# A change to a kernel

A Trainium2 kernel in raw Bass. Each change is traced through the code before it is run; then its result is given, and at the end why.

## The inputs

From the reference program:

~~~python
kernel_name = 'mk_conv_attn_hybrid_d2_conv_nhwc768_r4_8cf580'
~~~

The reference program's inputs, by name, type and shape:

~~~text
x: float32 [4, 16, 16, 192]
L0_conv_in_proj_w: float32 [192, 192]
L0_conv_conv_w: float32 [96, 1, 3, 3]
L0_conv_conv_b: float32 [96]
L0_conv_x_proj_w: float32 [4, 44, 96]
L0_conv_dt_projs_w: float32 [4, 96, 12]
L0_conv_dt_projs_b: float32 [4, 96]
L0_conv_A_logs: float32 [384, 16]
L0_conv_Ds: float32 [384]
L0_conv_out_norm_g: float32 [96]
L0_conv_out_norm_b: float32 [96]
L0_conv_out_proj_w: float32 [192, 96]
L1_attn_w_qkv: float32 [576, 192]
L1_attn_b_qkv: float32 [576]
L1_attn_w_proj: float32 [192, 192]
L1_attn_b_proj: float32 [192]
L1_attn_projection: float32 [64, 16]
L1_ffn_Wq: float32 [192, 192]
L1_ffn_bq: float32 [192]
L1_ffn_Wk: float32 [192, 192]
L1_ffn_bk: float32 [192]
L1_ffn_Wv: float32 [192, 192]
L1_ffn_bv: float32 [192]
L1_ffn_Wr: float32 [192, 12]
L1_ffn_br: float32 [12]
L1_ffn_Wo: float32 [192, 192]
L1_ffn_bo: float32 [192]
L1_ffn_ln_g: float32 [192]
L1_ffn_ln_b: float32 [192]
~~~

## The kernel

This version passes the check below. Parts that the changes do not touch are left out, as marked.

~~~python
from contextlib import ExitStack
import concourse.bass as bass
from concourse import mybir
F32 = mybir.dt.float32
BF16 = mybir.dt.bfloat16
ALU = mybir.AluOpType
ACT = mybir.ActivationFunctionType
AX_X = mybir.AxisListType.X
P = 128
IMAGES, SIDE, CH = 4, 16, 192
L = SIDE * SIDE
HALVES = 2
IMG = IMAGES // HALVES
TOK = IMG * L
TILES = TOK // P
CK = CH // 2
DI, NS, RANK, DIRS = 96, 16, 12, 4
GRP = P // NS
UNITS = DI // GRP
CHUNK = 32
CHUNKS = DI // CHUNK
PER_CHUNK = CHUNK // GRP
XROWS = RANK + 2 * NS
GN_SIZE = CH // 32
HEADS, HD, FEAT, TOPK = 12, 16, 64, 6
HPC = CK // HD
PAIRS = HEADS // 2
KERNEL_EPS = 0.001
PER_ROUND = TOPK // 2
RING = 3
SLOTS = 3
STATE_SLOTS = 4
Y_LAG = 3
SOFTPLUS_LINEAR = 40.0
SERIES_BELOW = 0.0025
LAG = 1
PRE_RAW, PRE_CLIP, PRE_EXP, PRE_SERIES, PRE_LN = -1, 0, 1, 2, 2
PRE_MAX, PRE_MAX_SERIES, PRE_INP = 3, 4, 4
PRE_HI, PRE_REST, PRE_MID, PRE_LO = (5, 5), (6, 7), (7, 8), (8, 8)
LOG_MAX = 82.0
CONST2 = 3 + 1 + HPC + TOPK
ONES = 9
BEHIND = (0, 0, 0, 6)
FIRST_STEP = 4
ADD_Y = 3
ACC_ROWS = IMG * (SIDE + 2) - 2
SCANS = HALVES * DIRS
SLOT_COUNT = SCANS * UNITS
FINAL_RING = 8
ATTN_STEPS = (["yT", "yn", "gT", "o", "tn", "tT", "q0", "q1", "q2", "kv00", "kv01", "kv10", "kv11", "cx", "at", "aT",
               "p", "un", "hT", "lg", "cr"])
HEAD_STEPS = ["s0", "t0", "s1", "w0", "t1", "w1"]
FFN_STEPS = ["wqk", "wv", "fq", "fk", "fv"] + HEAD_STEPS + ["fo", "rn"]
WEIGHT_STEPS = (["w_out", "w_pbd"] + [f"w_qk{i}{rc}{c}" for i in range(2) for rc in range(2) for c in range(2)]
                + ["w_v", "w_proj", "w_f0", "w_f1", "w_f2"])
PE_COST = {"q0": 2.4, "q1": 2.4, "q2": 2.4, "kv00": 2.3, "kv01": 2.3, "kv10": 2.3, "kv11": 2.3, "cx": 3, "at": 3.5, "wqk": 2,
           "wv": 2, "fq": 2.4, "fk": 1.6, "fv": 2, "o": 3, "p": 3, "lg": 4, "s0": 2.5, "s1": 2.5, "t0": 2.5, "t1": 2.5}
PE_COST_ELSE = 1.5
PE_ROOM = 4.0
FRONT_BESIDE = ((1, "xh"), (8, "conv0"), (16, "conv1"), (19, "silu"), (21, "z"))
WEIGHTS_FIRST = 14
UNITS_AFTER = {step: 1 for step in ("q0", "q1", "q2", "kv00", "kv01", "kv10", "wqk", "wv", "fq", "fk")}
UNITS_AFTER_ELSE = 2
NO_PRODUCT = {"yn", "tn", "un", "rn", "conv0", "conv1", "silu"}
def side_work():
    beside = [[] for _ in range(SLOT_COUNT)]
    for at, step in FRONT_BESIDE:
        beside[at].append((step, 1))
    for i, step in enumerate(WEIGHT_STEPS):
        beside[WEIGHTS_FIRST + 2 * i].append((step, 0))
    steps = ATTN_STEPS + FFN_STEPS
    done, ready = [0, 0], [DIRS * UNITS + FIRST_STEP, DIRS * UNITS + FIRST_STEP + 1]
    for u in range(DIRS * UNITS, SLOT_COUNT):
        held = 0.0
        for n in (0, 1):
            if ready[n] > u or done[n] >= (len(steps) if n == 0 else done[0]):
                continue
            step = steps[done[n]]
            if step in HEAD_STEPS and n % IMG:
                continue
            if held and held + PE_COST.get(step, PE_COST_ELSE) > PE_ROOM:
                continue
            held += PE_COST.get(step, PE_COST_ELSE)
            beside[u].append((step, n))
            done[n] += 1
            ready[n] = u + UNITS_AFTER.get(step, UNITS_AFTER_ELSE)
    at = {step: i for i, step in enumerate(steps)}
    done += [0, 0]
    rest = []
    while min(done) < len(steps):
        for n in range(IMAGES):
            if done[n] == len(steps) or (n and done[n - 1] < min(len(steps), done[n] + 1 + BEHIND[n])):
                continue
            if n >= IMG and (done[n] == at["tT"] and done[n - IMG] <= at["fv"] or done[n] == at["un"] and done[n - IMG] <= at["fo"]):
                continue
            rest.append((steps[done[n]], n))
            done[n] += 1
    return beside, rest
def products(step, n):
    if step in NO_PRODUCT:
        return []
    if step in WEIGHT_STEPS:
        return [step]
    if step in HEAD_STEPS:
        heads = range(int(step[1]), TOPK, 2)
        return {"s": [f"s{n}{j}" for j in heads], "t": [f"pt{n}{j}" for j in heads], "w": [f"pv{n}"] * (step == "w0")}[step[0]]
    return [f"{step}_{n}"]
def preparing(u, at):
    n = (u - at) // UNITS + 1
    if u == 0 and at < 0:
        return 1
    return n if (u - at) % UNITS == 0 and 1 <= n < SCANS and (at >= 0 or n > 1) else None
def ring_plan():
    beside, rest = side_work()
    names = ["w_in", "gm0", "w_xp", "w_dt", "gv0", "w_alog", "xh0_0", "xh1_0", "w_fold", "gm1", "z_0", "gv1", "d0"]
    for u in range(SLOT_COUNT):
        if preparing(u, PRE_RAW):
            names.append(f"d{preparing(u, PRE_RAW)}")
        for item in beside[u]:
            names += products(*item)
    early = len(names)
    for item in rest:
        names += products(*item)
    plan, held = {}, [0] * FINAL_RING
    for i, name in enumerate(names):
        at = i % RING if i < early else (i - early) % FINAL_RING
        plan[name] = (i, at, held[at])
        held[at] += 1
    return plan
def hybrid_kernel(nc, x, in_proj_w, conv_w, conv_b, x_proj_w, dt_w, dt_b, A_logs, Ds, norm_g, norm_b, out_proj_w,
                  w_qkv, b_qkv, w_proj, b_proj, projection, Wq, bq, Wk, bk, Wv, bv, Wr, br, Wo, bo, ln_g, ln_b, out):
    ring = ring_plan()
    x_d = x.rearrange("b h w c -> (b h w) c").rearrange("(t p) c -> p t c", p=P)
    out_d = out.rearrange("b h w c -> (b h w) c").rearrange("(t p) c -> p t c", p=P)
    with ExitStack() as ctx:
        ctx.enter_context(nc.allow_non_contiguous_dma(reason="small parameter vectors"))
        def sb(name, shape, dt=F32):
            return ctx.enter_context(nc.sbuf_tensor(name, shape, dt))
        def shared(name, *tenants):
            def words(shape, dt):
                n = 1
                for d in shape[1:]:
                    n *= d
                return n * (2 if dt == BF16 else 4) // 4
            room = sb(name, [P, max(sum(words(*t) for t in tenant) for tenant in tenants)])
            views = []
            for tenant in tenants:
                at = 0
                for shape, dt in tenant:
                    ap = room[0:shape[0], at:at + words(shape, dt)]
                    at += words(shape, dt)
                    if dt == BF16:
                        ap = ap.bitcast(BF16)
                    dims = "abcde"[:len(shape) - 1]
                    if len(dims) > 1:
                        ap = ap.rearrange(f"p ({' '.join(dims)}) -> p {' '.join(dims)}",
                                          **{d: shape[1 + i] for i, d in enumerate(dims)})
                    views.append(ap)
            return views
        def sem(name):
            return ctx.enter_context(nc.semaphore(name))
        step_bc = [ctx.enter_context(nc.psum_tensor(f"step_bc{i}", [P, TOK], F32)) for i in range(2)]
        inp_bc = [ctx.enter_context(nc.psum_tensor(f"inp_bc{i}", [P, TOK], F32)) for i in range(2)]
        y_acc = ctx.enter_context(nc.psum_tensor("y_acc", [P, TOK], F32))
        banks = [ctx.enter_context(nc.psum_tensor(f"ring{i}", [P, TOK], F32)) for i in range(RING)]
        banks += step_bc + inp_bc + [y_acc]
        def bank(name):
            return banks[ring[name][1]]
        x_tok = sb("x_tok", [P, HALVES * TILES, CH])
        cw = sb("cw", [DI, 9])
        cb = sb("cb", [DI, 2])
        dtb = sb("dtb", [DI, DIRS])
        dsk = sb("dsk", [DI, DIRS])
        gb = sb("gb", [P, 3, CH])
        proj = sb("proj", [FEAT, HD])
        wr = sb("wr", [CK + 1, 2, HEADS])
        wo = sb("wo", [CK, 2, CH])
        ident = sb("ident", [P, P])
        avg6 = sb("avg6", [CK, CK])
        band = sb("band", [P, 2 * DI - GRP])
        spread = sb("spread", [DI, PER_CHUNK, P], BF16)
        dmatch = sb("dmatch", [CK, HD])
        tri = sb("tri", [1, HEADS, HEADS])
        slot_no = sb("slot_no", [CK, TOPK])
        neg_half = sb("neg_half", [P, 8])
        a_log = sb("a_log", [P, DIRS * UNITS])
        a_neg = sb("a_neg", [P, DIRS * UNITS])
        outT = sb("outT", [DI, CH])
        dsum = sb("dsum", [DI, 1])
        qw = sb("qw", [CK + 1, 2, HEADS * FEAT])
        kvw = sb("kvw", [CK + 1, 2, 2, HPC * FEAT + CK])
        pjT = sb("pjT", [CK + 1, 2, CH])
        fT = sb("fT", [CK, 3, 2, CH + 1])
        qkvw, pjw, fw, kp = shared("room_a", [([CK, 6, CH + 1], F32), ([CK, 2, CH + 1], F32), ([CK, 3, 2, CH], F32)],
                                   [([P, TILES, HEADS * FEAT], F32)])
        xnT, irep, prep, pmask, qp = shared(
            "room_b", [([CK, 2, HALVES * TOK], F32), ([FEAT, HPC, FEAT], F32), ([FEAT, HPC, HD], F32), ([CK, HPC, FEAT], F32)],
            [([P, PAIRS, TOK], F32)])
        valr = sb("valr", [1, IMG, 3 * HEADS, HD])
        acc, opw, hn = shared("room_e", [([DI, ACC_ROWS, SIDE], F32), ([CK, 2, DI], F32)], [([P, TILES, CH], F32)])
        inT, dtT, yn, gt, eq = shared("room_f", [([CK, 2, CH], F32), ([RANK, DIRS, DI], F32)],
                                      [([P, TILES, DI], F32), ([1, HEADS, HEADS], F32), ([1, HEADS, HEADS], F32)])
        inw, xpw, dtw, alog, ze, tn = shared("room_h", [([DI, 2, CH], F32), ([XROWS, DIRS, DI], F32), ([DI, DIRS, RANK], F32),
                                                        ([DIRS * UNITS, P], F32)], [([P, TILES, DI], F32)],
                                             [([P, TILES, CH], F32)])
        sg, gT = shared("room_i", [([DI, TOK], F32)], [([DI, TOK], F32)])
        stack, prob1, probT1 = shared("room_s", [([DI, 2, CHUNKS, 2 * TOK], BF16)],
                                      [([P, PER_ROUND, 2, L], F32), ([P, PER_ROUND, 2, L], F32)])
        prob = [sb("prob0", [P, PER_ROUND, 2, L]), prob1]
        probT = [sb("probT0", [P, PER_ROUND, 2, L]), probT1]
        fq = [sb("fq0", [CK, 2, L])]
        fk = [sb(f"fk{i}", [CK, L]) for i in range(IMG)]
        fv = [sb(f"fv{i}", [P, 2, TOPK, 2 * HD]) for i in range(IMG)]
        wsv = [sb(f"wsv{i}", [CK + 1, 2, CK]) for i in range(IMG)]
        wos = [sb(f"wos{i}", [CK + 1, CH]) for i in range(IMG)]
        xpad, wsel1 = shared("room_w", [([DI, IMG, SIDE + 2, SIDE + 2], F32)], [([CK + 1, 2, 3, CK], F32)])
        wsel = [sb("wsel0", [CK + 1, 2, 3, CK]), wsel1]
        pbd, cT0 = shared("room_j", [([CK, HPC * FEAT], F32)], [([CK + 1, L], F32)])
        cT = [cT0, sb("cT1", [CK + 1, L])]
        b_rep = sb("b_rep", [P, 2, TOK])
        c_rep = sb("c_rep", [P, 2, TOK])
        pre_w = sb("pre_w", [DI, DIRS, DI + 2 * NS])
        bc = sb("bc", [P, TOK])
        spl = sb("spl", [DI, TOK])
        spe = sb("spe", [DI, TOK])
        sps = sb("sps", [DI, TOK])
        step2 = sb("step2", [DI, 2, TOK])
        hi = sb("hi", [DI, 2, TOK], BF16)
        mid = sb("mid", [DI, 2, TOK], BF16)
        lo = sb("lo", [DI, 2, TOK], BF16)
        sel_m = sb("sel_m", [CK, IMG, 2, TOPK, HD])
        sel_u = sb("sel_u", [CK, IMG, 2, TOPK, HD])
        (xs_room,) = shared("room_g", [([P, HALVES, DIRS, TOK], F32)])
        xs = xs_room[0:DI]
        later = xs_room[:, 0, 1:DIRS, :].rearrange("p k t -> p (k t)")
        fq.append(xs_room[0:CK, 0, 0, :].rearrange("p (c l) -> p c l", c=2))
        n = TILES * CH
        ao = later[:, 0:n].rearrange("p (t c) -> p t c", t=TILES)
        res = later[:, n:2 * n].rearrange("p (t c) -> p t c", t=TILES)
        conv_out = [acc[:, b * (SIDE + 2):b * (SIDE + 2) + SIDE, :].rearrange("p y x -> p (y x)") for b in range(IMG)]
        gst = sb("gst", [CK, 2 * IMAGES, 6])
        gmv = sb("gmv", [CK, 2 * IMAGES, 2])
        gdv = sb("gdv", [CK, 2 * IMAGES])
        gmean = sb("gmean", [CK, 2 * IMAGES])
        gva = sb("gva", [CK, 2 * IMAGES])
        gve = sb("gve", [CK, 2 * IMAGES])
        gsq = sb("gsq", [CK, 2 * IMAGES])
        grs = sb("grs", [CK, 2 * IMAGES])
        gbi = sb("gbi", [CK, 2 * IMAGES])
        z = sb("z", [P, HALVES, TILES, DI])
        decay = sb("decay", [P, SLOTS, IMG, L])
        state = sb("state", [P, STATE_SLOTS, TOK])
        outp = sb("outp", [P, SLOTS, TOK])
        y_sum = sb("y_sum", [DI, TOK])
        mst = sb("mst", [P, 4, TILES, 6])
        mv = sb("mv", [P, 4, TILES, 2])
        rs = sb("rs", [P, 4, TILES])
        tT = sb("tT", [CK + 1, 2, TOK])
        aT = hT = tT
        v1 = sb("v1", [P, TILES, HEADS, HD + 1])
        cbd = sb("cbd", [P, IMG, PAIRS, 2 * (HD + 1)])
        arec = sb("arec", [P, TILES, HEADS])
        rin = sb("rin", [CK + 1, 2, IMG])
        lg = sb("lg", [1, IMG, HEADS])
        rank = sb("rank", [1, IMG, HEADS])
        val = sb("val", [1, IMG, 3, HEADS])
        msum = sb("msum", [1, IMG, HEADS])
        col = sb("col", [CK, 3, 2, IMG])
        hot = sb("hot", [CK, 2, 2, IMG, TOPK])
        nmax = [sb(f"nmax{i}", [P, PER_ROUND, 2]) for i in range(2)]
        nmaxs = [sb(f"nmaxs{i}", [P, PER_ROUND, 2]) for i in range(2)]
        psum_row = [sb(f"psum_row{i}", [P, PER_ROUND, 2]) for i in range(2)]
        prec = [sb(f"prec{i}", [P, PER_ROUND, 2]) for i in range(2)]
        gn_banks = [step_bc[0], step_bc[1], inp_bc[0], inp_bc[1]]
        S = {n: sem("s_" + n) for n in (
            "w_in w_op w_xp w_alog w_small w_gb w_qkv w_proj w_ffn w_wo w_bo zeroed const const2 ones ident filled repl small neg_a "
            "gn_turned gn_stats gn_dev gn_var gn_eps gn_rsqrt gn_bias xn padded z_kept gate_e gate_s conv conv_e xs0 xs "
            "a_exp raw b_there c_there sp_t sp_s sp_l sp_max sp_in sp_exp sp_ln step hi rest mid lo bc_step bc_inp decay drive state outp y_mm y_ev y_part "
            "stat_y agg_y eps_y rsqrt_y norm_y gate stat_t agg_t eps_t rsqrt_t norm_t ctx_lo a_rec att "
            "stat_u agg_u eps_u rsqrt_u norm_u router_in logit_eq rank slot_of vals val_rows hot sel "
            "stat_r agg_r eps_r rsqrt_r norm_r wsel_zero fin"
        ).split()}
        S["outd"] = [sem(f"s_outd{b}") for b in range(IMG)]
        S["stack"] = [sem(f"s_stack{j}") for j in range(CHUNKS)]
        S["x"] = [sem(f"s_x{h}") for h in range(HALVES)]
        for n in ("key", "prob_max", "prob_bias", "prob", "prob_rec", "prob_divided", "weighed"):
            S[n] = [sem(f"s_{n}{i}") for i in range(2)]
        free = [sem(f"s_free{i}") for i in range(FINAL_RING)]
        beside, rest = side_work()
        def fetched(eng, name):
            eng.wait_ge(S["filled"], ring[name][0] + 1)
        def reuse(eng, name):
            _, at, held = ring[name]
            if held:
                eng.wait_ge(free[at], held)
        def taken(eng, name):
            eng.wait_ge(freed(name), ring[name][2] + 1)
        def freed(name):
            return free[ring[name][1]]
        def round_of(n, j):
            return n // IMG * 2 + j % 2, j // 2, n // IMG * TOPK + j % 2 * PER_ROUND + j // 2
        def round_before(n, j):
            return (n, j - 1) if j % 2 else (n - IMG, j + 1) if n >= IMG else None
        def key_count(n, step):
            return 4 * (n // IMG) + 2 * int(step[2]) + int(step[3]) + 1
        block = ctx.enter_context(nc.Block())
        @block.sync
        def _(sp):
            for h in range(HALVES):
                sp.dma_start(x_tok[:, h * TILES:(h + 1) * TILES, :], x_d[:, h * TILES:(h + 1) * TILES, :]).then_inc(S["x"][h], 16)
            sp.dma_start(inw[:], in_proj_w.rearrange("(o p) c -> p o c", p=DI)).then_inc(S["w_in"], 16)
            sp.dma_start(xpw[:], x_proj_w.rearrange("k r c -> r k c")).then_inc(S["w_xp"], 16)
# ... lines 313 to 336 left out
            def repeat(n, at, dst, gone, there):
                if n >= 2:
                    sp.wait_ge(S[gone], UNITS * (n - 1))
                for c in range(GRP):
                    sp.dma_start(dst[c * NS:(c + 1) * NS, n % 2, :], bc[at:at + NS, :]).then_inc(S[there], 16)
            for n in range(SCANS):
                taken(sp, f"d{n}")
                repeat(n, DI, b_rep, "drive", "b_there")
                if n > 0:
                    repeat(n, DI + NS, c_rep, "outp", "c_there")
                if n >= 2:
                    sp.wait_ge(S["bc_inp"], UNITS * (n - 1))
                for j in range(CHUNKS):
                    for part, (src, s) in enumerate(((hi, "hi"), (mid, "mid"), (lo, "lo"))):
                        sp.wait_ge(S[s], 2 * (n + 1))
                        sp.dma_start(stack[CHUNK * part:CHUNK * (part + 1), n % 2, j, :],
                                     src[CHUNK * j:CHUNK * (j + 1), :, :]).then_inc(S["stack"][j], 16)
                    if n == 0 and j == 0:
                        repeat(n, DI + NS, c_rep, "outp", "c_there")
            for n in range(IMAGES):
# ... lines 357 to 362 left out
        def _(pool):
# ... lines 364 to 392 left out
            def inv_sqrt(dst, src, ready, count, done):
                pool.wait_ge(S[ready], count)
                g.tensor_tensor(dst, src, neg_half[0:dst.shape[0], 0:dst.shape[1]], ALU.pow).then_inc(S[done], 1)
# ... lines 396 to 412 left out
            def orders(h):
                pool.wait_ge(S["xs0"], IMG * (h + 1))
                grid = xs[:, h, 0, :].rearrange("p (b y x) -> p b x y", b=IMG, x=SIDE)
                rows = xs[:, h, 0, :].rearrange("p (b l) -> p b l", b=IMG)
                for b in range(IMG):
                    g.tensor_copy(xs[:, h, 1, b * L:(b + 1) * L].rearrange("p (x y) -> p x y", x=SIDE),
                                  grid[:, b, :, :]).then_inc(S["xs"], 1)
                g.tensor_copy(xs[:, h, 2, :].rearrange("p (b l) -> p b l", b=IMG), rows[:, :, ::-1]).then_inc(S["xs"], 1)
                for b in range(IMG):
                    g.tensor_copy(xs[:, h, 3, b * L:(b + 1) * L].rearrange("p (x y) -> p x y", x=SIDE),
                                  grid[:, b, ::-1, ::-1]).then_inc(S["xs"], 1)
            def series(n):
                pool.wait_ge(S["sp_exp"], n + 1)
                pool.wait_ge(S["sp_max"], n)
                g.tensor_scalar(sps[:], spe[:], -0.5, 1.0, ALU.mult, ALU.add).then_inc(S["sp_t"], 1)
                pool.wait_ge(S["sp_t"], n + 1)
                g.tensor_tensor(sps[:], sps[:], spe[:], ALU.mult).then_inc(S["sp_s"], 1)
            def left_of_mid(n, i):
                pool.wait_ge(S["mid"], 2 * n + i + 1)
                g.tensor_tensor(lo[:, i, :], step2[:, i, :], mid[:, i, :], ALU.subtract).then_inc(S["lo"], 1)
            def weigh(u):
                n, g12 = u // UNITS, u % UNITS
                if g12 == 0:
                    pool.wait_ge(S["c_there"], 16 * GRP * (n + 1))
                pool.wait_ge(S["state"], u + 1)
                if u >= SLOTS:
                    pool.wait_ge(S["y_mm"], u - SLOTS + 1)
                g.tensor_tensor(outp[:, u % SLOTS, :], state[:, u % STATE_SLOTS, :], c_rep[:, n % 2, :],
                                ALU.mult).then_inc(S["outp"], 1)
# ... lines 442 to 456 left out
            for u in range(SLOT_COUNT):
                if u > 0:
                    weigh(u - 1)
                if preparing(u, PRE_SERIES):
                    series(preparing(u, PRE_SERIES))
                for i in range(2):
                    if preparing(u, PRE_LO[i]):
                        left_of_mid(preparing(u, PRE_LO[i]), i)
                for item in beside[u - LAG] if u >= LAG else []:
                    side(*item)
            weigh(SLOT_COUNT - 1)
# ... lines 468 to 472 left out
        def _(act):
            a = nc.scalar
            def evac(name, *copies):
                fetched(act, name)
                for dst, src in copies:
                    ins = a.copy(dst, src)
                ins.then_inc(freed(name), 1)
# ... lines 480 to 484 left out
            def group_normed(h, b):
                for c in range(2):
                    s = 4 * h + 2 * c + b
                    a.activation(xnT[:, c, h * TOK + b * L:h * TOK + (b + 1) * L],
                                 gn_banks[2 * h + c][0:CK, b * L:(b + 1) * L],
                                 ACT.Identity, bias=gbi[:, s:s + 1], scale=grs[:, s:s + 1]).then_inc(S["xn"], 1)
# ... lines 491 to 537 left out
            def weights(step):
                if step == "w_out":
                    evac("w_out", (outT[:], bank("w_out")[0:DI, 0:CH]))
                elif step[:4] == "w_qk":
                    i, rc, c = (int(d) for d in step[4:])
                    rows, n = CK + c, HPC * FEAT
                    dst = qw[0:rows, c, rc * n:(rc + 1) * n] if i == 0 else kvw[0:rows, c, rc, 0:n]
                    evac(step, (dst, bank(step)[0:rows, 0:n]))
                elif step in ("w_v", "w_proj"):
                    srcs = bank(step)[:, 0:2 * CH].rearrange("p (c o k) -> p c o k", c=2, o=2)
                    dsts = [kvw[0:CK + c, c, :, HPC * FEAT:] if step == "w_v" else
                            pjT[0:CK + c, c, :].rearrange("p (o k) -> p o k", o=2) for c in range(2)]
                    evac(step, *[(dsts[c], srcs[0:CK + c, c, :, :]) for c in range(2)])
                elif step[:3] == "w_f":
                    evac(step, (fT[:, int(step[3]), :, 0:CH], bank(step)[0:CK, 0:2 * CH].rearrange("p (o k) -> p o k", o=2)))
            def pre_raw(n):
                fetched(act, f"d{n}")
                if n > 0:
                    act.wait_ge(S["lo"], 2 * n)
                a.activation(step2[:, 0, :], bank(f"d{n}")[0:DI, :], ACT.Identity,
                             bias=dtb[:, n % DIRS:n % DIRS + 1]).then_inc(S["raw"], 1)
                if n > 0:
                    act.wait_ge(S["b_there"], 16 * GRP * n)
                    act.wait_ge(S["c_there"], 16 * GRP * n)
                a.copy(bc[DI:, :], bank(f"d{n}")[DI:, :]).then_inc(freed(f"d{n}"), 1)
            def pre_softplus(n):
                act.wait_ge(S["sp_in"], n + 1)
                if n > 0:
                    act.wait_ge(S["sp_s"], n)
                a.activation(spe[:], spl[:], ACT.Exp).then_inc(S["sp_exp"], 1)
                act.wait_ge(S["sp_exp"], n + 1)
                a.activation(spl[:], spe[:], ACT.Ln, bias=1.0).then_inc(S["sp_ln"], 1)
            def pre_hi(n, i):
                act.wait_ge(S["step"] if i else S["sp_max"], n + 1)
                if n > 0:
                    for j in range(CHUNKS):
                        act.wait_ge(S["stack"][j], 16 * 3 * n)
                a.copy(hi[:, i, :], step2[:, i, :]).then_inc(S["hi"], 1)
            def pre_mid(n, i):
                act.wait_ge(S["rest"], 2 * n + i + 1)
                a.copy(mid[:, i, :], step2[:, i, :]).then_inc(S["mid"], 1)
            def expo(u):
                act.wait_ge(S["bc_step"], u + 1)
                if u >= SLOTS:
                    act.wait_ge(S["state"], u - SLOTS + 1)
                at = u % (DIRS * UNITS)
                a.activation(decay[:, u % SLOTS, :, 1:L],
                             step_bc[u % 2][:, :].rearrange("p (b l) -> p b l", b=IMG)[:, :, 1:L],
                             ACT.Exp, scale=a_neg[:, at:at + 1]).then_inc(S["decay"], 1)
            def turned_probs(n, j):
                p, i = n % IMG, j // 2
                if j % 2:
                    fetched(act, f"pv{n}")
                elif n >= IMG:
                    act.wait_ge(S["weighed"][p], n // IMG)
                name = f"pt{n}{j}"
                evac(name, (probT[p][:, i, :, :].rearrange("p a b -> p (a b)"), bank(name)[:, :]))
            def exp_scores(n, j):
                p = n % IMG
                _, i, count = round_of(n, j)
                name = f"s{n}{j}"
                act.wait_ge(S["prob_bias"][p], count + 1)
                before = round_before(n, j)
                if before:
                    fetched(act, "pt%d%d" % before)
                for q in range(2):
                    a.activation(prob[p][:, i, q, :], bank(name)[:, q * L:(q + 1) * L], ACT.Exp,
                                 bias=nmaxs[p][:, i, q:q + 1], scale=HD ** -0.5,
                                 accum_out=psum_row[p][:, i, q:q + 1]).then_inc(S["prob"][p] if q == 0 else freed(name), 1)
            def side(step, n):
                h, b = n // IMG, n % IMG
# ... lines 609 to 617 left out
                elif step in ("tT", "aT"):
                    if step == "tT" and n >= IMG:
                        fetched(act, f"fv_{n - IMG}")
                    evac(name, (tT[0:CK, :, img], bank(name)[0:CK, :].rearrange("p (c l) -> p c l", c=2)))
                elif step == "hT":
                    fetched(act, name)
                    for c in range(2):
                        a.activation(hT[0:CK, c, img], bank(name)[0:CK, c * L:(c + 1) * L], ACT.Copy,
                                     accum_out=rin[0:CK, c, b:b + 1]).then_inc(S["router_in"] if c == 0 else freed(name), 1)
                elif step[:2] == "kv":
                    t, j = 2 * b + int(step[2]), int(step[3])
# ... lines 629 to 652 left out
                elif step in ("fq", "fk"):
                    if step == "fq":
                        evac(name, (fq[p][:].rearrange("p e l -> p (e l)") if b == 0 else fq[p].rearrange("p e l -> p (e l)"),
                                    bank(name)[0:CK, :]))
                    else:
                        evac(name, (fk[p][:], bank(name)[0:CK, 0:L]))
                elif step == "fv":
# ... lines 660 to 678 left out
            for u in range(SLOT_COUNT):
                expo(u)
                if preparing(u, PRE_RAW + LAG):
                    pre_raw(preparing(u, PRE_RAW + LAG))
                if preparing(u, PRE_EXP):
                    pre_softplus(preparing(u, PRE_EXP))
                for i in range(2):
                    if preparing(u, PRE_HI[i]):
                        pre_hi(preparing(u, PRE_HI[i]), i)
                    if preparing(u, PRE_MID[i]):
                        pre_mid(preparing(u, PRE_MID[i]), i)
                for item in beside[u - LAG] if u >= LAG else []:
                    side(*item)
            for item in beside[SLOT_COUNT - LAG]:
# ... lines 693 to 696 left out
        def _(dve):
# ... lines 698 to 702 left out
            def group_stats(h):
                for c in range(2):
                    dve.wait_ge(S["gn_turned"], 2 * h + c + 1)
                    for b in range(IMG):
                        v.bn_stats(gst[:, 4 * h + 2 * c + b, :], gn_banks[2 * h + c][0:CK, b * L:(b + 1) * L]).then_inc(S["gn_stats"], 1)
                dve.wait_ge(S["gn_stats"], 8 * h + 4)
                for s in range(4 * h, 4 * h + 4):
                    v.bn_aggr(gmv[:, s, :], gst[:, s, :]).then_inc(S["gn_stats"], 1)
            def group_scales(h):
# ... lines 712 to 721 left out
                fetched(dve, f"gv{h}")
                v.tensor_scalar(gve[:, four], bank(f"gv{h}")[0:CK, 0:4], 1e-5, None, ALU.add).then_inc(freed(f"gv{h}"), 1)
                taken(dve, f"gv{h}")
                v.tensor_scalar(gmean[:, four], gmean[:, four], -1.0, None, ALU.mult).then_inc(S["gn_eps"], 1)
                dve.wait_ge(S["gn_rsqrt"], h + 1)
                v.tensor_tensor(gbi[:, four], gmean[:, four], grs[:, four], ALU.mult).then_inc(S["gn_bias"], 1)
# ... lines 728 to 730 left out
            fetched(dve, "w_alog")
            v.tensor_scalar(a_log[:], bank("w_alog")[:, 0:DIRS * UNITS], LOG_MAX, None, ALU.min).then_inc(freed("w_alog"), 1)
            v.memset(v1[:, :, :, HD:HD + 1], 1.0).then_inc(S["ones"], 1)
            v.memset(cbd[:], 0.0).then_inc(S["ones"], 1)
            v.memset(rin[CK:CK + 1, :, :], float(L)).then_inc(S["ones"], 1)
            dve.wait_ge(S["w_small"], 64)
            def front(step, h):
                if step in ("conv0", "conv1"):
                    for i in (range(5) if step == "conv0" else range(5, 9)):
                        window = xpad[:].rearrange("p b y x -> p (b y) x")[:, i // 3:i // 3 + ACC_ROWS, i % 3:i % 3 + SIDE]
                        sums = acc[:]
                        if i == 0:
                            taken(dve, f"xh_{h}")
                            dve.wait_ge(S["xs0"], IMG * h)
                            v.tensor_scalar(sums, window, cw[:, 0:1], cb[:, 0:1], ALU.mult, ALU.add).then_inc(S["conv"], 1)
                        else:
                            dve.wait_ge(S["conv"], 9 * (IMG + h - 1) + i)
                            v.scalar_tensor_tensor(sums, window, cw[:, i:i + 1], sums, ALU.mult, ALU.add).then_inc(S["conv"], 1)
# ... lines 749 to 759 left out
            def weights(step):
                if step == "w_out":
                    dve.wait_ge(S["w_qkv"], 48)
                    dve.wait_ge(S["ident"], 1)
                    v.tensor_copy(prep[:], proj[:].unsqueeze(1).to_broadcast([FEAT, HPC, HD])).then_inc(S["repl"], 1)
                    v.tensor_copy(irep[:], ident[0:FEAT, 0:FEAT].unsqueeze(1).to_broadcast([FEAT, HPC, FEAT])).then_inc(S["repl"], 1)
                if step == "w_pbd":
                    fetched(dve, "w_pbd")
                    dve.wait_ge(S["const"], 8)
                    v.scalar_tensor_tensor(pbd[:], bank("w_pbd")[0:CK, 0:HPC * FEAT], float(HD) ** -0.25,
                                           pmask[:].rearrange("p a b -> p (a b)"), ALU.mult, ALU.mult).then_inc(freed("w_pbd"), 1)
            for b in range(IMG):
                taken(dve, f"xh{b}_0")
                for i in range(9):
                    window = xpad[:, b, i // 3:i // 3 + SIDE, i % 3:i % 3 + SIDE]
                    sums = conv_out[b].rearrange("p (y x) -> p y x", y=SIDE)
                    if i == 0:
                        v.tensor_scalar(sums, window, cw[:, 0:1], cb[:, 0:1], ALU.mult, ALU.add).then_inc(S["conv"], 1)
                    else:
                        dve.wait_ge(S["conv"], 9 * b + i)
                        v.scalar_tensor_tensor(sums, window, cw[:, i:i + 1], sums, ALU.mult, ALU.add).then_inc(S["conv"], 1)
# ... lines 781 to 785 left out
            dve.wait_ge(S["a_exp"], 1)
            v.tensor_scalar(a_neg[:], a_neg[:], -1.0, None, ALU.mult).then_inc(S["neg_a"], 1)
            v.memset(wsel[0][:], 0.0).then_inc(S["wsel_zero"], 1)
            for i in range(IMG):
                v.memset(cT[i][CK:CK + 1, :], 1.0).then_inc(S["ones"], 1)
            v.reduce_sum(dsum[:], dsk[:], AX_X).then_inc(S["small"], 1)
            def pre_clip(n):
                dve.wait_ge(S["raw"], n + 1)
                v.tensor_scalar(spl[:], step2[:, 0, :], SOFTPLUS_LINEAR, None, ALU.min).then_inc(S["sp_in"], 1)
            def pre_ln(n):
                dve.wait_ge(S["sp_ln"], n + 1)
                v.scalar_tensor_tensor(spl[:], spe[:], SERIES_BELOW, spl[:], ALU.is_ge, ALU.mult).then_inc(S["sp_l"], 1)
            def pre_max(n):
                dve.wait_ge(S["sp_l"], 2 * n + 1)
                v.tensor_tensor(step2[:, 0, :], step2[:, 0, :], spl[:], ALU.max).then_inc(S["sp_l"], 1)
            def pre_max_series(n):
                dve.wait_ge(S["sp_l"], 2 * n + 2)
                dve.wait_ge(S["sp_s"], n + 1)
                v.tensor_tensor(step2[:, 0, :], step2[:, 0, :], sps[:], ALU.max).then_inc(S["sp_max"], 1)
            def pre_inp(n):
                h, k = n // DIRS, n % DIRS
                dve.wait_ge(S["sp_max"], n + 1)
                if k > 0:
                    dve.wait_ge(S["xs"], 5 * (h + 1))
                v.tensor_tensor(step2[:, 1, :], step2[:, 0, :], xs[:, h, k, :], ALU.mult).then_inc(S["step"], 1)
            def left_of_hi(n, i):
                dve.wait_ge(S["hi"], 2 * n + i + 1)
                v.tensor_tensor(step2[:, i, :], step2[:, i, :], hi[:, i, :], ALU.subtract).then_inc(S["rest"], 1)
            def drive_of(u):
                n = u // UNITS
                if u % UNITS == 0:
                    dve.wait_ge(S["b_there"], 16 * GRP * (n + 1))
                dve.wait_ge(S["bc_inp"], u + 1)
                v.tensor_tensor(inp_bc[u % 2][:, :], b_rep[:, n % 2, :], inp_bc[u % 2][:, :],
                                ALU.mult).then_inc(S["drive"], 1)
            def scan(u):
                dve.wait_ge(S["drive"], u + 1)
                dve.wait_ge(S["decay"], u + 1)
                if u >= STATE_SLOTS:
                    dve.wait_ge(S["outp"], u - STATE_SLOTS + 1)
                v.tensor_tensor_scan(state[:, u % STATE_SLOTS, :], decay[:, u % SLOTS, :, :].rearrange("p b l -> p (b l)"),
                                     inp_bc[u % 2][:, :], 0.0, ALU.mult, ALU.add).then_inc(S["state"], 1)
            def add_y(n):
                h, k = n // DIRS, n % DIRS
                dve.wait_ge(S["y_mm"], UNITS * (n + 1))
                rows = y_sum[:].rearrange("p (b l) -> p b l", b=IMG)
                turned = y_sum[:].rearrange("p (b y x) -> p b x y", b=IMG, x=SIDE)
# ... lines 833 to 840 left out
                elif k == 2:
                    v.tensor_tensor(rows, rows, y_acc[0:DI, :].rearrange("p (b l) -> p b l", b=IMG)[:, :, ::-1],
                                    ALU.add).then_inc(S["y_ev"], 1)
                else:
                    for b in range(IMG):
                        src = y_acc[0:DI, b * L:(b + 1) * L].rearrange("p (x y) -> p x y", x=SIDE)
                        if k == 3:
                            src = src[:, ::-1, ::-1]
                        v.tensor_tensor(turned[:, b, :, :], turned[:, b, :, :], src, ALU.add).then_inc(S["y_ev" if b else "y_part"], 1)
            def statistics(n, i, src_of, tag, eps):
                b = n % IMG
                for t in range(2):
                    v.bn_stats(mst[:, i, 2 * b + t, :], src_of(t)).then_inc(S["stat_" + tag], 1)
                dve.wait_ge(S["stat_" + tag], 2 * (n + 1))
                for t in range(2):
                    v.bn_aggr(mv[:, i, 2 * b + t, :], mst[:, i, 2 * b + t, :]).then_inc(S["agg_" + tag], 1)
                dve.wait_ge(S["agg_" + tag], 2 * (n + 1))
                v.tensor_scalar(mv[:, i, 2 * b:2 * b + 2, 1], mv[:, i, 2 * b:2 * b + 2, 1], eps, None, ALU.add).then_inc(S["eps_" + tag], 1)
            def normed(n, i, dst, src_of, tag):
                b = n % IMG
                dve.wait_ge(S["rsqrt_" + tag], n + 1)
                for t in range(2):
                    v.tensor_scalar(dst[:, 2 * b + t, :], src_of(t), mv[:, i, 2 * b + t, 0:1], rs[:, i, 2 * b + t:2 * b + t + 1],
                                    ALU.subtract, ALU.mult).then_inc(S["norm_" + tag], 1)
            def normed_affine(n, i, dst, src_of, tag, gain, bias, product=None):
                b = n % IMG
                dve.wait_ge(S["rsqrt_" + tag], n + 1)
                dve.wait_ge(S["w_gb"], 64)
                each = 3 if product else 4
                for t in range(2):
                    v.scalar_tensor_tensor(dst[:, 2 * b + t, :], src_of(t), mv[:, i, 2 * b + t, 0:1], gain, ALU.subtract,
                                           ALU.mult).then_inc(freed(product) if product and t == 1 else S["norm_" + tag], 1)
                dve.wait_ge(S["norm_" + tag], each * n + each - 2)
                if product:
# ... lines 875 to 878 left out
            def residual(dst, src, name):
                fetched(dve, name)
                v.tensor_tensor(dst, src, bank(name)[:, 0:2 * CH].rearrange("p (t c) -> p t c", t=2), ALU.add).then_inc(freed(name), 1)
                taken(dve, name)
            def route(n):
# ... lines 884 to 886 left out
                lg_, val_, rank_, msum_ = lg[:, b, :], val[:, b, :, :], rank[:, b, :], msum[:, b, :]
                v.tensor_scalar(lg_, bank(name)[0:1, 0:HEADS], 1.0 / L, None, ALU.mult).then_inc(freed(name), 1)
                taken(dve, name)
                li = lg_.unsqueeze(2).to_broadcast([1, HEADS, HEADS])
# ... lines 891 to 899 left out
                dve.wait_ge(S["rank"], 5 * n + 4)
                v.tensor_scalar(val_[:, 2, :], rank_, float(TOPK), None, ALU.is_lt).then_inc(S["rank"], 1)
                dve.wait_ge(S["rank"], 5 * n + 5)
                v.tensor_tensor(gt[:], tri[:], val_[:, 2, :].unsqueeze(1).to_broadcast([1, HEADS, HEADS]), ALU.mult).then_inc(S["slot_of"], 1)
# ... lines 904 to 909 left out
            def row_max(n, j):
                p = n % IMG
                _, i, count = round_of(n, j)
                name = f"s{n}{j}"
                fetched(dve, name)
                v.tensor_reduce(nmax[p][:, i, :], bank(name)[:, :].rearrange("p (q k) -> p q k", q=2), AX_X, ALU.max).then_inc(S["prob_max"][p], 1)
                dve.wait_ge(S["prob_max"][p], count + 1)
                before = round_before(n, j)
                if before:
                    taken(dve, "s%d%d" % before)
                v.tensor_scalar(nmaxs[p][:, i, :], nmax[p][:, i, :], -(HD ** -0.5), None, ALU.mult).then_inc(S["prob_bias"][p], 1)
            def divide_by_sum(n, j):
                p = n % IMG
                _, i, count = round_of(n, j)
                taken(dve, f"s{n}{j}")
                v.reciprocal(prec[p][:, i, :], psum_row[p][:, i, :]).then_inc(S["prob_rec"][p], 1)
                dve.wait_ge(S["prob_rec"][p], count + 1)
                for q in range(2):
                    v.tensor_scalar(prob[p][:, i, q, :], prob[p][:, i, q, :], prec[p][:, i, q:q + 1], None,
                                    ALU.mult).then_inc(S["prob_divided"][p], 1)
            def keep_heads(n):
                dve.wait_ge(S["weighed"][n % IMG], n // IMG + 1)
                v.tensor_copy(cT[n % IMG][0:CK, :], bank(f"pv{n}")[0:CK, 0:L]).then_inc(freed(f"pv{n}"), 1)
            def side(step, n):
# ... lines 934 to 953 left out
                elif step[0] == "q":
                    fetched(dve, name)
                    i = 2 * int(step[1])
                    v.tensor_scalar(qp[:, i:i + 2, b * L:(b + 1) * L], bank(name)[:, :].rearrange("p (i l) -> p i l", i=2),
                                    KERNEL_EPS, KERNEL_EPS, ALU.add, ALU.max).then_inc(freed(name), 1)
                elif step[:2] == "kv":
                    t, j, w = 2 * b + int(step[2]), int(step[3]), HPC * FEAT
                    fetched(dve, name)
                    v.tensor_scalar(kp[:, t, j * w:(j + 1) * w], bank(name)[:, 0:w], KERNEL_EPS, KERNEL_EPS,
                                    ALU.add, ALU.max).then_inc(S["key"][b], 1)
                elif step == "at":
                    fetched(dve, name)
# ... lines 966 to 968 left out
                    for t in range(2):
                        v.tensor_tensor(ao[:, 2 * b + t, :].rearrange("p (h d) -> p h d", d=HD), src[:, t, :, 0:HD],
                                        arec[:, 2 * b + t, :].unsqueeze(2).to_broadcast([P, HEADS, HD]),
                                        ALU.mult).then_inc(S["att"] if t == 0 else freed(name), 1)
                elif step == "p":
                    residual(tk, tk, name)
# ... lines 975 to 1029 left out
            for u in range(SLOT_COUNT):
                if u % UNITS == ADD_Y and u > UNITS:
                    add_y(u // UNITS - 1)
                drive_of(u)
                scan(u)
                for at, part in ((PRE_CLIP, pre_clip), (PRE_LN, pre_ln), (PRE_MAX, pre_max), (PRE_MAX_SERIES, pre_max_series), (PRE_INP, pre_inp)):
                    if preparing(u, at):
                        part(preparing(u, at))
                for i in range(2):
                    if preparing(u, PRE_REST[i]):
                        left_of_hi(preparing(u, PRE_REST[i]), i)
                for item in beside[u - LAG] if u >= LAG else []:
                    side(*item)
            add_y(SCANS - 1)
            for item in beside[SLOT_COUNT - LAG]:
                side(*item)
# ... lines 1046 to 1048 left out
        def _(pe):
            t_ = nc.tensor
            idn = ident[:]
            def begin(name):
                reuse(pe, name)
                return bank(name)
            def done(ins):
                ins.then_inc(S["filled"], 1)
            pe.wait_ge(S["ident"], 1)
            def turn_input(h):
                pe.wait_ge(S["x"][h], 16)
                for c in range(2):
                    for t in range(TILES):
                        ins = t_.transpose(gn_banks[2 * h + c][0:CK, t * P:(t + 1) * P],
                                           x_tok[:, h * TILES + t, c * CK:(c + 1) * CK], idn)
                    ins.then_inc(S["gn_turned"], 1)
            def group_means(h):
                b_ = begin(f"gm{h}")
                pe.wait_ge(S["const"], 8)
                pe.wait_ge(S["gn_stats"], 8 * h + 8)
                done(t_.matmul(b_[0:CK, 0:4], avg6[:], gmv[:, 4 * h:4 * h + 4, 0], start=True, stop=True))
            def group_vars(h):
                b_ = begin(f"gv{h}")
                pe.wait_ge(S["gn_var"], h + 1)
                done(t_.matmul(b_[0:CK, 0:4], avg6[:], gva[:, 4 * h:4 * h + 4], start=True, stop=True))
# ... lines 1074 to 1092 left out
            pe.wait_ge(S["w_alog"], 16)
            done(t_.transpose(b_[:, 0:DIRS * UNITS], alog[:], ident[0:DIRS * UNITS, 0:DIRS * UNITS]))
            turn_input(1)
            taken(pe, "w_in")
# ... lines 1097 to 1108 left out
            def front(step, h):
                b_ = begin(f"{step}_{h}")
                pe.wait_ge(S["xn"], 4 * (h + 1))
                if step == "xh":
                    for c in range(2):
                        ins = t_.matmul(b_[0:DI, :], inT[:, c, 0:DI], xnT[:, c, h * TOK:(h + 1) * TOK], start=(c == 0), stop=(c == 1))
                else:
                    for t in range(TILES):
                        for c in range(2):
# ... lines 1118 to 1121 left out
            def weights(name):
# ... lines 1123 to 1136 left out
                elif name in ("w_v", "w_proj"):
                    w, base = (qkvw, 4) if name == "w_v" else (pjw, 0)
                    if name == "w_proj":
                        pe.wait_ge(S["w_proj"], 32)
                    for c in range(2):
                        for o in range(2):
                            ins = t_.transpose(b_[0:CK + c, (2 * c + o) * CK:(2 * c + o + 1) * CK],
                                               w[:, base + o, c * CK:(c + 1) * CK + c], ident[0:CK, 0:CK])
                else:
                    pe.wait_ge(S["w_ffn"], 96)
                    for oc in range(2):
# ... lines 1148 to 1151 left out
            def pre(n):
                h, k = n // DIRS, n % DIRS
                if k == 0:
                    pe.wait_ge(S["xs0"], IMG * (h + 1))
                else:
                    pe.wait_ge(S["xs"], 5 * (h + 1))
                b_ = begin(f"d{n}")
                done(t_.matmul(b_[:, :], pre_w[:, k, :], xs[:, h, k, :], start=True, stop=True))
            def spread_out(u):
                n, g12 = u // UNITS, u % UNITS
                j, q = g12 // PER_CHUNK, g12 % PER_CHUNK
                if q == 0:
# ... lines 1164 to 1172 left out
            def sum_states(u):
                n, g12 = u // UNITS, u % UNITS
                pe.wait_ge(S["outp"], u + 1)
                if g12 == 0 and n > 0:
                    pe.wait_ge(S["y_ev"], n)
                at = DI - GRP - GRP * g12
                t_.matmul(y_acc[0:DI, :], band[:, at:at + DI], outp[:, u % SLOTS, :],
                          start=(g12 == 0), stop=(g12 == UNITS - 1)).then_inc(S["y_mm"], 1)
            def scores(n, r):
                p = n % IMG
                heads = range(r, TOPK, 2)
                banks_ = [begin(f"s{n}{j}") for j in heads]
                for q in range(2):
                    for j, b_ in zip(heads, banks_):
                        rows = slice(2 * HD * (j // 2), 2 * HD * (j // 2 + 1))
                        ins = t_.matmul(b_[:, q * L:(q + 1) * L], fq[p][rows, r, q * P:(q + 1) * P], fk[p][rows, :],
                                        start=True, stop=True)
                        if q == 1:
                            done(ins)
            def turn_probs(n, r):
                p = n % IMG
                for j in range(r, TOPK, 2):
                    b_ = begin(f"pt{n}{j}")
                    pe.wait_ge(S["prob_divided"][p], 2 * (round_of(n, j)[2] + 1))
                    for kt in range(2):
                        for q in range(2):
                            ins = t_.transpose(b_[:, (2 * kt + q) * P:(2 * kt + q + 1) * P],
                                               prob[p][:, j // 2, q, kt * P:(kt + 1) * P], idn)
                    done(ins)
            def weigh_values(n, r):
                p = n % IMG
                b_ = begin(f"pv{n}") if r == 0 else bank(f"pv{n}")
                for j in range(r, TOPK, 2):
                    taken(pe, f"pt{n}{j}")
                for kt in range(2):
                    for j in range(r, TOPK, 2):
                        ins = t_.matmul(b_[2 * HD * (j // 2):2 * HD * (j // 2 + 1), 0:L], fv[p][:, kt, j, :],
                                        probT[p][:, j // 2, kt, :], start=(r == 0 and kt == 0), stop=(r == 1 and kt == 1))
                if r == 0:
                    done(ins)
                else:
                    ins.then_inc(S["weighed"][p], 1)
            def turn(b_, src, b):
                for c in range(2):
                    for t in range(2):
                        ins = t_.transpose(b_[0:CK, c * L + t * P:c * L + (t + 1) * P], src[:, 2 * b + t, c * CK:(c + 1) * CK], idn)
                done(ins)
            def side(step, n):
                h, b = n // IMG, n % IMG
                p = b
                if step in NO_PRODUCT:
                    return
                if step in WEIGHT_STEPS:
                    weights(step)
                    return
                if step in ("xh", "z"):
                    front(step, n)
                    return
                if step in HEAD_STEPS:
                    {"s": scores, "t": turn_probs, "w": weigh_values}[step[0]](n, int(step[1]))
                    return
                b_ = begin(f"{step}_{n}")
                at0 = b * L
# ... lines 1236 to 1330 left out
                elif step in ("fq", "fk"):
                    taken(pe, f"wqk_{n}")
                    for u, which in enumerate((0, 1) if step == "fq" else (2,)):
                        for c in range(2):
                            ins = t_.matmul(b_[0:CK, u * L:(u + 1) * L], wsel[p][0:CK + c, c, which, :],
# ... lines 1336 to 1365 left out
            for u in range(SLOT_COUNT):
                if u + 1 < SLOT_COUNT:
                    spread_out(u + 1)
                if u >= Y_LAG:
                    sum_states(u - Y_LAG)
                if preparing(u, PRE_RAW):
                    pre(preparing(u, PRE_RAW))
                for item in beside[u]:
                    side(*item)
            for u in range(SLOT_COUNT - Y_LAG, SLOT_COUNT):
                sum_states(u)
            pe.wait_ge(S["y_ev"], SCANS)
            for item in rest:
                side(*item)
_INS = ["x"] + ["L0_conv_" + n for n in ("in_proj_w", "conv_w", "conv_b", "x_proj_w", "dt_projs_w", "dt_projs_b", "A_logs",
# ... lines 1381 to 1383 left out
_OUTS = [((4, 16, 16, 192), "float32")]
def kernel(**inputs):
# ... lines 1386 to 1391 left out
    for name in _INS:
        a = _np.ascontiguousarray(inputs[name])
        arrays[f"in_{name}_dram"] = a
        args.append(nc.dram_tensor(f"in_{name}_dram", a.shape, _mybir.dt.from_np(a.dtype), kind="ExternalInput").ap())
    for i, (shape, dtype) in enumerate(_OUTS):
        dt = _mybir.dt.from_np(_np.dtype(dtype))
        args.append(nc.dram_tensor(f"out_{i}_dram", shape, dt, kind="ExternalOutput").ap())
    hybrid_kernel(nc, *args)
    r = _run(nc, [arrays], core_ids=[0])
    got = tuple(r.results[0][f"out_{i}_dram"] for i in range(len(_OUTS)))
    return got[0]
~~~

## The check

Each version is built for the chip and then run in the instruction-level simulator with its race detector on. The run must end, and the outputs must be finite and agree with the reference within bounds. A version can fail by a data race, a semaphore race, a deadlock, NaN or inf, wrong values, a read of memory that it has not written, or a refusal by the build. The simulator fills memory that was never written with NaN and refuses most reads of bytes that still belong to an earlier tile.

## Change 1, to the kernel above

~~~diff
--- before.py
+++ after.py
@@ -34,9 +34,10 @@
 SOFTPLUS_LINEAR = 40.0
 SERIES_BELOW = 0.0025
 LAG = 1
-PRE_RAW, PRE_CLIP, PRE_EXP, PRE_SERIES, PRE_LN = -1, 0, 1, 2, 2
-PRE_MAX, PRE_MAX_SERIES, PRE_INP = 3, 4, 4
-PRE_HI, PRE_REST, PRE_MID, PRE_LO = (5, 5), (6, 7), (7, 8), (8, 8)
+PRE_RAW, PRE_CLIP, PRE_EXP, PRE_SERIES, PRE_LN = -4, -3, -2, -1, -1
+PRE_MAX, PRE_MAX_SERIES, PRE_INP = 0, 1, 2
+PRE_HI, PRE_REST, PRE_MID, PRE_LO = (2, 3), (4, 5), (5, 6), (6, 6)
+SECOND_LATER = 3
 LOG_MAX = 82.0
 CONST2 = 3 + 1 + HPC + TOPK
 ONES = 9
@@ -107,9 +108,9 @@
     return [f"{step}_{n}"]
 def preparing(u, at):
     n = (u - at) // UNITS + 1
-    if u == 0 and at < 0:
+    if u == max(0, at + SECOND_LATER - (at > PRE_INP)):
         return 1
-    return n if (u - at) % UNITS == 0 and 1 <= n < SCANS and (at >= 0 or n > 1) else None
+    return n if (u - at) % UNITS == 0 and 1 < n < SCANS else None
 def ring_plan():
     beside, rest = side_work()
     names = ["w_in", "gm0", "w_xp", "w_dt", "gv0", "w_alog", "xh0_0", "xh1_0", "w_fold", "gm1", "z_0", "gv1", "d0"]
~~~

### Trace

**1. The hunks.**
- Hunk 1 moves every preparation offset about three units earlier. PRE_INP now sits alone at 2, PRE_HI splits into (2, 3), and SECOND_LATER is new. It touches `spl/spe/sps/step2/hi/mid/lo/bc`, `stack`, `b_rep/c_rep`, and the slot at which `d{n}` takes a ring bank.
- Hunk 2 changes `preparing`: n=1 gets its own formula, while n=2..7 use the periodic one.

**2. Slots by hand.** For n=1, `max(0, at + 3 - (at > 2))`:
- RAW 0 (PE), RAW+LAG 0 (ACT), CLIP 0, EXP 1, SERIES/LN 2, MAX 3, MAX_SERIES 4, INP 5
- HI 5,5; REST 6,7; MID 7,8; LO 8,8

Only INP differs from the old slots (4 became 5). For n=2:
- PE 8, ACT raw 9, CLIP 9, EXP 10, SERIES/LN 11, MAX 12, MAX_SERIES 13, INP 14
- HI 14,15; REST 16,17; MID 17,18; LO 18,18

For n=7, PE is at 68 and LO at 78. At u=80 the formula gives n=8, which `n < SCANS` excludes. Each n occurs once per stage, in rising order.

**3. Does preparation 2 run over preparation 1?** ACT raw(2) at u=9 waits `S["lo"]` ≥ 4, and Pool issues both lo(1,·) at u=8 after ACT's mid(1,1) at 8. `step2` is thus drained before it is overwritten, and Pool needs nothing from ACT u=9 to get there.

**4. `bc` reuse.** raw(n) waits `b_there` and `c_there` ≥ 128n. For n=2, repeats 0 and 1 have no ring-back wait. For n=3 (ACT u=21), repeat(2) needs drive ≥ 12 and outp ≥ 12, met by u=12. For n=7 (ACT u=69), repeat(6) needs 60, and weigh(59) is at Pool u=60. SP reaches repeat(6) after stack 5, whose lo is at u=54. No cycle.

**5. Softplus scratch.**
- EXP(n) waits `sp_in` n+1 and `sp_s` n. The DVE read of `spe` by LN(n-1) feeds `sp_l`, which MAX waited on before CLIP(n).
- The two tensor_tensor steps of `series` wait `sp_exp`, `sp_max` ≥ n and `sp_t`, covering `sps`.
- MAX_SERIES waits `sp_l` 2n+2 and `sp_s` n+1.

Every value crosses engines behind a count, so the new distances cannot open a data race on this scratch.

**6. Does the HI/INP split leave a hole?** For n=1, all in u=5, hi(0) waits `sp_max` 2 and hi(1) waits `step` 2. DVE produces step after scan(5), which needs expo(5), issued before both on ACT. For n=2, hi(0) at 14 reads `step2[:,0]` beside INP's read of it, so both only read. REST(0) rewrites it at 16, after INP on the same DVE. Is same-engine queue order enough for that WAR? REST waits hi 2n+1 only, but mid-window DVE scans and their semaphore waits intervene. By the Trainium skill's VectorE page, the next Vector op does not start until the pipe empties, apart from the unwaited cases it names. The `scan` waits here are on `drive` of the same engine, so INP is behind them.

**7. Stack slots.** stack(n) waits `bc_inp` ≥ 12(n-1), covering scan n-2 in that slot. hi(n) waits stack[j] ≥ 48n, so DMAs of two preparations never share `stack[j]` in flight. This matters because the Trainium skill's DMA page warns that two DMAs in flight on one semaphore can fill each other's count. Likewise repeat(n+1) follows taken d(n+1), which waited on `b_there` and `c_there`. For n=2, hi at 14 comes after stack(1), released by lo at 8. The stack is needed at spread_out(24) in PE u=23, and lo(2) is at 18.

**8. Ring order.** `ring_plan` and the PE loop both put d{n} before `beside[u]`, so `filled` indices agree. d now falls at 0, 8, 20, 32, 44, 56, 68. ACT frees d at u+1 after expo(u+1), whose spread_out(u+1) precedes PE's sides in u. A side in u that needs d's bank is therefore served. By hand, image 0's side steps reach s0 at u=94, far from d7. `pv` starts only in `rest`, with eight banks, so in the ring of three no bank is held over three successors.

**9. Inputs and aliases.** pre(4) at PE u=32 waits `xs0` ≥ 4, and silu for half 1 is at ACT u=20. pre(5) waits `xs` ≥ 10. `ao`/`res` overwrite half-0 orders from about u=74, while the last half-0 INP is now u=26. Room_s tenants for image 1's heads appear only in `rest`.

**10. Left-out lines.** `front` and `spread_out` bodies are partly hidden. `sg` and `ze` are visible as separate rooms, and whether anything else borrows softplus scratch cannot be read.

**11. Weighing.** No fault was found. The riskiest new access is raw(2) writing `step2` one unit after preparation 1 ends, closed by `act.wait_ge(S["lo"], 2 * n)`. Next is the `bc` overwrite, closed by the two waits of 128n. The forecast is a pass, with the hidden `front` scratch as the residual risk.

Verdict before the run: it passes the check (chance of passing: 87 in 100).

### Result

The version passed the check. It also gave the right result on a Trainium2 chip.

## Why change 1 passed

A near version deadlocked:

~~~text
DeadlockException: Deadlock detected!
simulate(): machine quiescent with 8 timeline(s) still parked — deadlock:
  Core 0: ACT waits for PL, PL waits for ACT.
  Core 0: ACT is stuck at I-997 (Activation, kernel.py:558): s_lo (Sem151) is 3 and must be >= 4. PL I-500 (TensorTensor, kernel.py:433) would add 1, but PL is stuck at it; 12 more instructions would add to it.
  Core 0: PL is stuck at I-500 (TensorTensor, kernel.py:433): s_mid (Sem150) is 3 and must be >= 4. ACT I-1002 (TensorCopy, kernel.py:579) would add 1, but comes 3 instructions after I-997, where ACT is stuck; 12 more instructions would add to it.
[cut]
~~~

From that version to this one:

~~~diff
--- before.py
+++ after.py
@@ -109,5 +109,5 @@
 def preparing(u, at):
     n = (u - at) // UNITS + 1
-    if u == max(0, at + SECOND_LATER):
+    if u == max(0, at + SECOND_LATER - (at > PRE_INP)):
         return 1
     return n if (u - at) % UNITS == 0 and 1 < n < SCANS else None
~~~

The tightest place is the handover from preparation 1 to preparation 2. On ACT, `pre_raw(2)` falls at u=9 (-3 + 12) and waits `act.wait_ge(S["lo"], 2 * n)`, that is, 4. The fourth `lo` increment comes from Pool's `left_of_mid(1, 1)`, which waits for `mid` 4. That increment comes from ACT's `pre_mid(1, 1)`. ACT waits in program order, so `pre_mid(1, 1)` must be issued before `pre_raw(2)`.

In this version `- (at > PRE_INP)` places MID of n=1 at u=7 and 8 and LO at 8 and 8, so the wait can be met. In the near version `max(0, at + SECOND_LATER)` gives MID 8 and 9, and LO 9 and 9. At u=9 the ACT loop calls `pre_raw` before `pre_mid`, which closes the cycle. The message names exactly this: ACT I-997 needs `s_lo` 4 and sees 3, PL I-500 needs `s_mid` 4 and sees 3, and ACT I-1002, which would add it, stands behind I-997.

Later preparations have room: for n=3 raw falls at 21, while mid(2, 1) is at 18. The deciding rule comes from the code's loop order and waits, and the message confirms it.

The trace in hindsight. The forecast was right. Step 3 decided it: it puts mid(1,1) at ACT u=8 before raw(2) at u=9 and notes that Pool needs nothing from ACT u=9. In the near version Pool did need mid(1,1) from ACT u=9, and that closed the cycle. Step 8, "ACT frees d at u+1 after expo(u+1)", fails for d1: PE takes it at u=0 and ACT frees it at u=0 as well, as step 2 lists; the ring still holds. Step 1 says PRE_INP "now sits alone at 2", but the first PRE_HI offset is also 2. Step 5 calls both steps of `series` tensor_tensor, but the first is `g.tensor_scalar`; the waits it lists are right. Neither slip changes the forecast. Its "no bank is held over three successors" was asserted without a full count. Steps 8, 9 and 10 touch left-out lines, including `spread_out` and the side-step bodies. The simulator pass shows no deadlock or detected race in that run, and the chip run gave the right result.

To carry over. When software-pipeline offsets are moved and the first preparation has its own formula, check each engine's loop order where one preparation's first stage waits on the previous one's last stage: the instruction that feeds that wait must be issued earlier on the waiting engine.
